# A change to a kernel

A Trainium2 kernel in raw Bass. Each change is traced through the code before it is run; then its result is given, and at the end why.

## The kernel

This version passes the check below. Parts that the changes do not touch are left out, as marked.

~~~python
import math
from collections import namedtuple
from contextlib import ExitStack, contextmanager
import concourse.bass as bass
from concourse import mybir
ACT = mybir.ActivationFunctionType
ALU = mybir.AluOpType
AXX = mybir.AxisListType.X
F32 = mybir.dt.float32
U8 = mybir.dt.uint8
BF16 = mybir.dt.bfloat16
B_ALL = 32
P = 128
NB = 8
# ... lines 15 to 22 left out
def sublayer(nc, names):
    with ExitStack() as ctx:
# ... lines 25 to 33 left out
        for v in nums[1:] + [None]:
            if v is None or v != prev + 1:
                nc.gpsimd.sem_clear(range(first, prev + 1))
# ... lines 37 to 54 left out
def dve_ln_apply(nc, dve, E, s, k, src, dst, scale=None, shift=None):
# ... lines 56 to 70 left out
def dve_layernorm(nc, dve, E, s, k, src, dst, scale=None, shift=None):
# ... lines 72 to 75 left out
def act_layernorm(nc, act, E, s, k):
    act.wait_ge(s.ln_var, k + 1)
    nc.scalar.activation(E.ln_std[k % 8][:], E.ln_mv[k % 8][:, :, 1], ACT.Sqrt,
                         bias=E.eps5[:]).then_inc(s.ln_std, 1)
def act_rstd(nc, act, E, s, k):
    act.wait_ge(s.ln_var, k + 1)
    nc.scalar.activation(E.ln_std[k % 8][:], E.ln_mv[k % 8][:, :, 1], ACT.Ln, bias=E.eps5[:]).then_inc(s.ln_std, 1)
# ... lines 83 to 104 left out
    E.x_all = t("x_res", [P, B_ALL, P]); E.ctx_all = t("ctx_T", [DC, B_ALL, L])
    E.vmask_all = t("vmask8", [P, B_ALL, L], U8); E.tmask_all = t("tmask8", [P, B_ALL], U8)
    E.act_warm = t("act_warm", [P, 1])
    E.ln_stats = [t(f"ln_stats{i}", [P, GB, 6]) for i in range(8)]
    E.ln_mv = [t(f"ln_mv{i}", [P, GB, 2]) for i in range(8)]
    E.ln_std = [t(f"ln_std{i}", [P, GB]) for i in range(8)]
    E.ln_rstd = [t(f"ln_rstd{i}", [P, GB]) for i in range(8)]
    E.ps = ctx.enter_context(nc.psum_tensor("banks", [P, 8, 512], F32))
    def scratch(c):
        return lambda n, s: c.enter_context(nc.sbuf_tensor(f"{n}_{nc.next_id()}", s, F32))
    E.scratch = scratch
def l0_attn(nc, E):
    W, PS = E.w, E.ps
    NB = B_ALL
    H, D, DV, VK = 32, 32, 8, 16
    K = P + VK
    BV = H * 32
    SHIFT = [p if p % 16 >= 8 else p + 8 for p in range(32)]
    NJ = H * D // P
# ... lines 124 to 132 left out
    FIRST = ["X", "K0", "Q0", "V", "K1", "Q1", "K2", "Q2", "K3", "Q3"]
    def due(n):
        return [(item, n // NPR + 1) for item in TAKE[n % NPR]] if n // NPR + 1 < NP else []
    with sublayer(nc, "cst vkc one xt_ps xt kq_ps raw flip0 flip1 cosm sinm rot v_ps v s_ps mx sub_a sub ex pt_ps pt z_ps shuf lnz rz zt o_ps res" + LN) as (s, ctx):
# ... lines 137 to 175 left out
        with nc.Block() as block:
# ... lines 177 to 279 left out
            def _(act):
                nc.scalar.preload_act_table_set(EXP_LN)
                def take(item, p):
# ... lines 283 to 298 left out
                    bias = W.bq if a else W.bk
                    for jj in range(2):
                        ins = nc.scalar.activation(RAW[:, q % 2, a, jj, :], bank[:, jj * PTOK:(jj + 1) * PTOK], ACT.Identity,
                                                   bias=bias[:, 2 * r + jj:2 * r + jj + 1])
# ... lines 303 to 355 left out
            def _(dve):
# ... lines 357 to 394 left out
                def spread(m):
                    dve.wait_ge(s.z_ps, 2 * m + 2)
                    nc.vector.stream_shuffle(RZ[:, m % 2], z_of(m), SHIFT).then_inc(s.shuf, 1)
# ... lines 398 to 425 left out
def l0_xattn(nc, E, prefetch=()):
    W, PS = E.w, E.ps
    H, D = 8, 64
    NJ = H * D // P
# ... lines 430 to 433 left out
    with sublayer(nc, "xt_ps xt u_ps ua ud vz pz rb s_ps mx sub ex sm rz nm pt_ps pt zt_ps zt o_ps res w_ld" + LN) as (s, ctx):
# ... lines 435 to 449 left out
        def done(eng, u):
            if u % 2 == 0:
                eng.wait_ge(s.ua, u // 2 + 1)
            else:
                eng.wait_ge(s.ud, u // 2 + 1)
# ... lines 455 to 605 left out
def moe(nc, E, kind, prefetch=(), store=None):
    W, PS = E.w, E.ps
    NB = B_ALL
# ... lines 609 to 615 left out
    NPAIR = NG // 2
# ... lines 617 to 628 left out
        gp, k = divmod(u, S)
# ... lines 630 to 642 left out
    with sublayer(nc, "rm_stats rm_var rm_m2 rm_ms rm_std rm_rstd tn two xt_ps xt cn cn_ps cn_row lg_ps lg lgz m8 m8m rep sel sub ex "
# ... lines 644 to 679 left out
        with nc.Block() as block:
            @block.tensor
            def _(pe):
# ... lines 683 to 738 left out
                def down(u):
# ... lines 740 to 752 left out
                    if kind == "silu":
                        w2 = [W.sd[:] if e == NE else W.w2[:, e, :]]
                    else:
                        w2 = [W.w2[:, e, j, :] for j in range(hb)]
# ... lines 757 to 769 left out
                def bias(gp):
                    for g in (2 * gp, 2 * gp + 1):
                        pe.wait_ge(s.wtT, g + 1)
                        side_free(pe, f"B{g}")
                        for b in range(GB):
                            ins = nc.tensor.matmul(side(f"B{g}")[:, b * P:(b + 1) * P], WTT[:, g % 2, b * P:(b + 1) * P], W.b2, start=True, stop=True)
                        ins.then_inc(s.b2_ps, 1)
# ... lines 777 to 807 left out
            def _(act):
                def root(gp):
                    act.wait_ge(s.rm_ms, gp + 1)
                    nc.scalar.activation(std[:, gp % 2], ms[:, gp % 2], ACT.Ln, bias=eps[:]).then_inc(s.rm_std, 1)
# ... lines 812 to 834 left out
                def final_root(gp):
                    act.wait_ge(s.f_var, gp + 1)
                    nc.scalar.activation(FLV[:], FMV[:, :, 1], ACT.Ln, bias=E.eps5[:]).then_inc(s.f_ln, 1)
# ... lines 838 to 869 left out
                for u, (e, g) in enumerate(units):
                    if u >= 2 and kind in ("gelu", "silu"):
                        act.wait_ge(s.y_ps, u - 1)
                    if kind == "gelu":
                        for j in range(4):
                            act.wait_ge(s.h_ps, first[u] + j + 1)
                            ins = nc.scalar.activation(HT[:, u % 2, j, :], PS[:, (first[u] + j) % 4, :], ACT.Gelu,
                                                       bias=W.b1[:, e, j:j + 1]).then_inc(s.act_done, 1)
# ... lines 878 to 970 left out
            def _(dve):
# ... lines 972 to 1038 left out
                def share(gp):
# ... lines 1040 to 1048 left out
                    nc.vector.tensor_reduce(DEN[:], SX[:] if kind == "swiglu" else EX[:], AXX, ALU.add).then_inc(s.den, 1)
# ... lines 1050 to 1121 left out
                if kind == "swiglu":
                    nc.vector.tensor_copy(b1p[:], W.b1[:, :, 0, :])
                    nc.vector.tensor_scalar(b1lin[:], W.b1[:, :, 1, :], 1.0, None, ALU.add).then_inc(s.b1, 1)
                    dve.wait_ge(s.b1, 1)
# ... lines 1126 to 1172 left out
                dve.wait_ge(s.f_rs, NPAIR)
# ... lines 1174 to 1179 left out
SORTED = 8 * ROWS + 8 * P
ROW = 132
RESULTS = 2 * ROWS + (2 * B_ALL + 8) * P
def routed(nc, E, kind, rows, results, prefetch=(), store=None):
    W, PS = E.w, E.ps
    NB = B_ALL
# ... lines 1186 to 1188 left out
    NPAIR = NB // PB
    rms = kind in ("swiglu", "gated")
    K = 1 if kind == "gated" else 2
    NT = K * NB + NE - 1
    hb = {"swiglu": 2, "gelu": 4, "gated": 2}[kind]
    UP = 4 * P
    B1 = 4 if K == 2 else 0
    FIRST = UP + B1
    STAGED = FIRST + hb * P
    eps = {"swiglu": E.eps5, "gated": E.eps6}.get(kind)
    DOWN_SCALE = 1.0 / SLOPE if kind == "swiglu" else 1.0
    R = E.x
    LD, WB, ST, HELD = 8, 4, 4, 8
    FAR = float(1 << 20)
    copies = {"gated": {"act": (0, STAGED)}, "gelu": {"pool": (0, FIRST), "dve": (FIRST, STAGED)},
              "swiglu": {"act": (0, FIRST), "pool": (FIRST, STAGED)}}[kind]
    with sublayer(nc, "rm_stats rm_var rm_m2 rm_ms rm_std rm_rstd src xt_ps xt cn cn_ps cn_row lg_ps lg m8 m8m rep sel sub ex selx den rden wt "
# ... lines 1206 to 1221 left out
        BASE = sb("BASE", [P, NPAIR + 1, NE]); POS = sb("POS", [P, PB, NE]); IND = sb("IND", [P, PB, NE])
# ... lines 1223 to 1225 left out
        GE = sb("GE", [P, NT, NE]); GS = sb("GS", [P, NT, NE]); EJ = sb("EJ", [P, NT]); RW = sb("RW", [P, NT])
        LIM = sb("LIM", [P, NT]); AWAY = sb("AWAY", [P, NT]); DUMP = sb("DUMP", [P, NT])
        EJI = typed("EJI", [P, NT], mybir.dt.int32); RWI = typed("RWI", [P, NT], mybir.dt.int32)
        XR = sb("XR", [P, LD, ROW]); WR = sb("WR", [P, WB, STAGED]); XC = sb("XC", [P, 2, P]); HT = sb("HT", [P, 2, hb, P])
        T1 = sb("T1", [P, 2, 2, P]); T2 = sb("T2", [P, 2, 2, P]); T3 = sb("T3", [P, 2, 2, P])
        Y = sb("Y", [P, ST, P]); DST = typed("DST", [P, ST], mybir.dt.uint32)
        FST = sb("FST", [P, 2, GB, 6]); FMV = sb("FMV", [P, 2, GB, 2]); FLV = sb("FLV", [P, 2, GB]); FRS = sb("FRS", [P, 2, GB]); FNM = sb("FNM", [P, 2, GB])
# ... lines 1233 to 1238 stand in the diff
            return PS[:, g % 2, :]
        def logit_bank(gp):
            return PS[:, 2 + gp % 2, 0:PB * NE]
# ... lines 1242 to 1249 left out
        def held(eng, table, j, top):
            n = min(HELD, NT - j)
            regs = [eng.alloc_register(f"held{nc.next_id()}") for _ in range(n)]
            eng.load(regs, table[0:1, j:j + n])
            return [eng.snap(r, donate=True, min_val=0, max_val=top) for r in regs]
        def expert(e, part):
            return W.wall.rearrange("p e n -> p (e n)")[:, bass.ds(e * STAGED + part[0], part[1] - part[0])]
        def staged(eng, j):
            for who, sem in (("act", s.copy_act), ("pool", s.copy_pool), ("dve", s.copy_dve)):
                if who in copies:
                    eng.wait_ge(sem, j + 1)
        with nc.Block() as block:
            @block.tensor
            def _(pe):
# ... lines 1264 to 1289 left out
                def spread(gp):
                    pe.wait_ge(s.wt, gp + 1)
                    for g in (2 * gp, 2 * gp + 1):
                        if g >= 1:
                            pe.wait_ge(s.wtt, g)
                        for b in range(GB):
                            ins = nc.tensor.transpose(PS[0:NE, 6, b * P:(b + 1) * P], WT[:, gp % 2, (g % 2) * GB + b, :], E.ident)
                        ins.then_inc(s.wt_ps, 1)
                def bias(gp):
                    for g in (2 * gp, 2 * gp + 1):
                        pe.wait_ge(s.wtt, g + 1)
                        if g >= 1:
                            pe.wait_ge(s.base, g)
                        for b in range(GB):
                            ins = nc.tensor.matmul(PS[:, 7, b * P:(b + 1) * P], WTT[:, g % 2, b * P:(b + 1) * P], W.b2, start=True, stop=True)
                        ins.then_inc(s.b2_ps, 1)
# ... lines 1306 to 1334 left out
                pe.wait_ge(s.const, 2)
                for gp in range(NPAIR):
                    if gp + 1 < NPAIR:
                        turn(gp + 1)
# ... lines 1339 to 1347 stand in the diff
                for j in range(NT + 2):
                    if j < NT:
                        turn_rows(j)
                    if 1 <= j <= NT:
# ... lines 1352 to 1354 left out
            @block.sync
            def _(sp):
                for dst, part in prefetch:
# ... lines 1358 to 1364 stand in the diff
                        sp.wait_ge(s.dst, j - LD + 1)
                        if K == 2:
                            sp.wait_ge(s.y_sb, j - LD + 1)
                    sp.dma_start(XR[:, j % LD, :], rows[bass.ds(at[j % HELD], P), :]).then_inc(loads[j % LD], 16)
# ... lines 1369 to 1375 stand in the diff
                if prefetch:
                    sp.wait_ge(s.w_ld, 16 * len(prefetch))
                if store is not None:
# ... lines 1379 to 1383 left out
            def _(act):
                def root(gp):
                    act.wait_ge(s.rm_ms, gp + 1)
                    nc.scalar.activation(std[:, gp % 2], ms[:, gp % 2], ACT.Ln, bias=eps[:]).then_inc(s.rm_std, 1)
# ... lines 1388 to 1416 left out
                def columns_of_weights(gp):
                    for g in (2 * gp, 2 * gp + 1):
                        act.wait_ge(s.wt_ps, g + 1)
                        if g >= 2:
                            act.wait_ge(s.b2_ps, g - 1)
                        nc.scalar.copy(WTT[:, g % 2, :], PS[0:NE, 6, :]).then_inc(s.wtt, 1)
# ... lines 1423 to 1432 left out
                def bend(j):
# ... lines 1434 to 1438 left out
                    elif kind == "gelu":
                        if j >= 2:
                            act.wait_ge(s.y_ps, j - 1)
                        for c in range(4):
                            act.wait_ge(s.h_ps, 2 * j + 1 + c // 2)
                            ins = nc.scalar.activation(HT[:, j % 2, c, :], up_bank(j, c // 2)[:, (c % 2) * P:(c % 2 + 1) * P], ACT.Gelu,
                                                       bias=WR[:, j % WB, UP + c:UP + c + 1])
# ... lines 1446 to 1448 left out
                        if j >= 2:
                            act.wait_ge(s.hid, j - 1)
                        nc.scalar.activation(T2[:, j % 2], T1[:, j % 2], ACT.Silu, scale=SLOPE).then_inc(s.h_act, 1)
# ... lines 1452 to 1458 stand in the diff
                    nc.scalar.activation(FLV[:, g % 2], FMV[:, g % 2, :, 1], ACT.Ln, bias=E.eps5[:]).then_inc(s.f_ln, 1)
                    act.wait_ge(s.f_ln, g + 1)
                    nc.scalar.activation(FRS[:, g % 2], FLV[:, g % 2], ACT.Exp, scale=-0.5).then_inc(s.f_rs, 1)
                def final_apply(g):
                    act.wait_ge(s.f_nm, g + 1)
                    for b in range(GB):
                        x = E.x[:, g * GB + b, :]
                        ins = nc.scalar.activation(x, x, ACT.Identity, bias=FNM[:, g % 2, b:b + 1], scale=FRS[:, g % 2, b:b + 1])
# ... lines 1467 to 1472 left out
                for gp in range(NPAIR):
                    if gp + 1 < NPAIR:
                        if rms:
                            root(gp + 1)
                        source(gp + 1)
                    if K == 2:
# ... lines 1479 to 1486 stand in the diff
                for j in range(NT + 2):
                    if "act" in copies and j < NT:
                        if j % HELD == 0:
                            es = held(nc.scalar, EJI, j, NE - 1)
                        stage(j, es[j % HELD])
                    if rms and j < NT:
                        columns(j)
                    if 1 <= j <= NT:
                        bend(j - 1)
                    if kind == "swiglu" and j >= 2:
# ... lines 1497 to 1504 left out
            def _(pool):
                def move(gp):
# ... lines 1507 to 1512 left out
                    for i in range(PB):
                        t = gp * PB + i
                        for k in range(K):
                            nc.gpsimd.indirect_dma_start(out=rows, out_offset=bass.IndirectOffsetOnAxis(ap=IDX[:, k, t:t + 1], axis=0),
                                                         in_=SRC[:, t, k, :], in_offset=None,
                                                         bounds_check=SORTED - 1, oob_is_err=False).then_inc(E.moved, 16)
# ... lines 1519 to 1523 left out
                def send(j):
                    pool.wait_ge(s.dst, j + 1)
                    pool.wait_ge(s.y_sb, j + 1)
                    nc.gpsimd.indirect_dma_start(out=results, out_offset=bass.IndirectOffsetOnAxis(ap=DST[:, j % ST:j % ST + 1], axis=0),
                                                 in_=Y[:, j % ST, :], in_offset=None,
                                                 bounds_check=RESULTS - 1, oob_is_err=False).then_inc(stored[j % ST], 16)
# ... lines 1530 to 1547 left out
            def _(dve):
# ... lines 1549 to 1591 left out
                def share(gp):
# ... lines 1593 to 1596 left out
                    nc.vector.tensor_reduce(DEN[:], SX[:] if kind == "swiglu" else EX[:], AXX, ALU.add).then_inc(s.den, 1)
# ... lines 1598 to 1646 left out
                def table():
                    dve.wait_ge(s.total, NPAIR)
                    nc.vector.tensor_tensor(CNT[:], BASE[:, NPAIR, :], E.ebase, ALU.subtract).then_inc(s.cnt, 1)
# ... lines 1650 to 1659 left out
                    nc.vector.tensor_tensor(GE[:], bc(E.tileno[:, 0:NT].unsqueeze(2), [P, NT, NE]), bc(UPTO[:].unsqueeze(1), [P, NT, NE]),
# ... lines 1661 to 1663 left out
                    nc.vector.tensor_tensor(GS[:], GE[:], bc(STEP[:].unsqueeze(1), [P, NT, NE]), ALU.mult).then_inc(s.gs, 1)
# ... lines 1665 to 1670 left out
                    nc.vector.scalar_tensor_tensor(RW[:], E.tileno[:, 0:NT], float(P), RW[:], ALU.mult, ALU.add).then_inc(s.row, 1)
# ... lines 1672 to 1675 left out
                def padding():
# ... lines 1677 to 1685 left out
                    nc.vector.tensor_tensor(GS[:], GE[:], bc(DIFF[:].unsqueeze(1), [P, NT, NE]), ALU.mult).then_inc(s.gd, 1)
# ... lines 1687 to 1689 left out
                    nc.vector.scalar_tensor_tensor(LIM[:], E.tileno[:, 0:NT], -float(P), LIM[:], ALU.mult, ALU.add).then_inc(s.lim1, 1)
                    dve.wait_ge(s.lim1, 1)
                    nc.vector.tensor_scalar(LIM[:], LIM[:], VEND[:, 0:1], E.part[:, 0:1], ALU.add, ALU.is_le).then_inc(s.lim, 1)
                    dve.wait_ge(s.lim, 1)
                    nc.vector.tensor_scalar(AWAY[:], LIM[:], FAR, None, ALU.mult).then_inc(s.far, 1)
# ... lines 1695 to 1701 stand in the diff
                    dve.wait_ge(s.t_ps, j + 1)
                    if j >= 2:
                        dve.wait_ge(s.h_ps, 2 * (j - 1))
# ... lines 1705 to 1710 left out
                def clip(j):
                    b1 = WR[:, j % WB, UP:FIRST]
# ... lines 1713 to 1716 left out
                    for c in range(2):
                        ins = nc.vector.tensor_scalar(T1[:, j % 2, c, :], up_bank(j, 0)[:, c * P:(c + 1) * P], b1[:, c:c + 1], 7.0, ALU.add, ALU.min)
                    ins.then_inc(s.h_clip, 1)
                    dve.wait_ge(s.h_ps, 2 * j + 2)
                    for c in range(2):
                        ins = nc.vector.tensor_scalar(T3[:, j % 2, c, :], up_bank(j, 1)[:, c * P:(c + 1) * P], b1[:, 2 + c:3 + c], 8.0, ALU.add, ALU.min)
# ... lines 1723 to 1731 left out
                    else:
                        dve.wait_ge(s.h_clip, 2 * j + 2)
                        nc.vector.scalar_tensor_tensor(HT[:, j % 2], T3[:, j % 2], -6.0, T2[:, j % 2], ALU.max, ALU.mult).then_inc(s.hid, 1)
# ... lines 1735 to 1741 stand in the diff
                        nc.vector.tensor_copy(Y[:, j % ST, :], down_bank(j)).then_inc(s.y_sb, 1)
                def combine(g):
                    if K == 1:
                        dve.wait_ge(fetched[g], 16)
# ... lines 1746 to 1778 left out
                nc.vector.tensor_scalar(DUMP[:], E.tileno[:, 0:NT], float(P), E.part[:, 0:1], ALU.mult, ALU.add).then_inc(s.const, 1)
# ... lines 1780 to 1784 left out
                if kind == "swiglu":
                    lin = W.wall[:, :, UP + 2:UP + 4]
# ... lines 1787 to 1793 left out
                for gp in range(NPAIR):
                    pick(gp)
                    slots(gp)
                    if rms and gp + 2 < NPAIR:
# ... lines 1798 to 1801 left out
                if K == 2:
                    base(NPAIR - 1)
                padding()
                dve.wait_ge(s.far, 1)
                for j in range(NT + 3):
                    if j < NT:
# ... lines 1808 to 1813 left out
                    if 1 <= j <= NT:
                        if kind == "swiglu":
# ... lines 1816 to 1819 left out
                    if j >= 2 and j - 2 < NT and kind != "swiglu":
                        rows_out(j - 2)
                for g in range(NG + 1):
                    if g < NG:
                        combine(g)
# ... lines 1825 to 1833 stand in the diff
def l1_attn(nc, E):
    W, PS = E.w, E.ps
    H, D = 16, 8
    NG = B_ALL // GB
    KW = P + 1
    NW = P + H
    with sublayer(nc, "xt_ps xt q_ps k_ps v_ps mq rq kb mk eq ek qf kf v one kv_ps ks kvd n_ps den rz zn zt_ps zt o_ps rb res nb" + LN) as (s, ctx):
# ... lines 1841 to 1848 left out
        with nc.Block() as block:
# ... lines 1850 to 1915 left out
            def _(act):
                nc.scalar.preload_act_table_set(EXP_LN)
                act.wait_ge(s.nb, 1)
                for i in range(-1, NG + 2):
# ... lines 1920 to 1931 left out
                    if g < NG:
# ... lines 1933 to 1935 left out
                        nc.scalar.activation(EQ[:, g % 2, :], bank_q, ACT.Relu, scale=-1.0, bias=NB_Q[:]).then_inc(s.mq, 1)
                        if g >= 2:
                            act.wait_ge(s.n_ps, g - 1)
                        nc.scalar.activation(QF[:, g % 2, :], bank_q, ACT.Relu, bias=W.bq).then_inc(s.rq, 1)
# ... lines 1940 to 2023 left out
def xattn16(nc, E, prefetch=()):
    W, PS = E.w, E.ps
    NB = B_ALL
# ... lines 2027 to 2032 left out
    with sublayer(nc, "xt_ps xt k_ps k kd v_ps v one q_ps q s_ps mx sub ex sm rz nm pt_ps pt z_ps zt o_ps rb res w_ld" + LN) as (s, ctx):
# ... lines 2034 to 2061 left out
        with nc.Block() as block:
# ... lines 2063 to 2137 left out
            def _(act):
                nc.scalar.preload_act_table_set(EXP_LN)
                def unit(g, u):
# ... lines 2141 to 2146 left out
                    elif u == 1:
# ... lines 2148 to 2150 left out
                        nc.scalar.activation(KT[:, g % 2].rearrange("p b l -> p (b l)"), bank[:, 0:CG], ACT.Identity, bias=W.bk).then_inc(s.k, 1)
                    elif u == 3:
# ... lines 2153 to 2155 left out
                        nc.scalar.activation(QT[:, g % 2, :], bank, ACT.Identity, bias=W.bq).then_inc(s.q, 1)
# ... lines 2157 to 2255 left out
def gla(nc, E):
    W, PS = E.w, E.ps
    NG = B_ALL // GB
    D, C, NJ = 64, 64, 8
# ... lines 2260 to 2273 left out
    with sublayer(nc, "pair st var lnv rs nm xn xt gb u eg lg lm sq1 sq2 c1 c2 ss1 ss2 ssm lss rn n1 n2 va exs kqd rt dece dec t1 t2 qdt at s1 "
                      "o1 ot res") as (s, ctx):
        sb = E.scratch(ctx)
        ST = sb("ST", [P, GB, 6]); MV = sb("MV", [P, GB, 2]); LV = sb("LV", [P, GB]); RS = sb("RS", [P, GB]); NM = sb("NM", [P, GB])
# ... lines 2278 to 2284 left out
        def rows(k):
# ... lines 2286 to 2293 left out
        def ready(eng, u):
            eng.wait_ge(s.pair, POS[u] + 1)
        def freed(eng, n, t):
            if n == "X":
                eng.wait_ge(s.xt, t + 1)
            elif n == "G":
                eng.wait_ge(s.gb, t + 1)
            elif n == "K1":
                eng.wait_ge(s.c1, t + 1)
            elif n == "K2":
                eng.wait_ge(s.c2, t + 1)
            elif n == "V":
                eng.wait_ge(s.va, t + 1)
            elif n == "T1":
                eng.wait_ge(s.t1, t + 1)
            elif n == "T2":
                eng.wait_ge(s.t2, t + 1)
            elif n == "ES":
                eng.wait_ge(s.exs, t + 1)
            elif n == "DF":
                eng.wait_ge(s.dece, t + 1)
            elif n == "SC":
                eng.wait_ge(s.at, t + 1)
            elif n == "QS":
                eng.wait_ge(s.qdt, t + 1)
                eng.wait_ge(s.s1, t + 1)
            elif n == "O":
                eng.wait_ge(s.ot, t + 1)
            else:
                eng.wait_ge(s.res, t + 1)
        with nc.Block() as block:
# ... lines 2325 to 2405 left out
            def _(act):
                nc.scalar.preload_act_table_set(EXP_LN)
                for n, t in ORDER:
# ... lines 2409 to 2411 left out
                    if n == "ap":
                        act.wait_ge(s.var, t + 1)
                        nc.scalar.activation(LV[:], MV[:, :, 1], ACT.Ln, bias=E.eps5[:]).then_inc(s.lnv, 1)
# ... lines 2415 to 2422 left out
                    elif n == "X":
# ... lines 2424 to 2426 left out
                        nc.scalar.activation(XT[:, p], pr[:, 0:GT], ACT.Identity, bias=W.ln1b, scale=W.ln1w).then_inc(s.xt, 1)
# ... lines 2428 to 2455 left out
                    elif n == "l":
                        act.wait_ge(s.eg, t + 1)
                        nc.scalar.activation(LA[:, p], LA[:, p], ACT.Ln, bias=E.one[:]).then_inc(s.lg, 1)
# ... lines 2459 to 2461 left out
                    elif n == "r":
# ... lines 2463 to 2465 left out
                        nc.scalar.activation(RN[:, p], SS[:, p], ACT.Exp, scale=-0.5, bias=E.ln2_20[:]).then_inc(s.rn, 1)
# ... lines 2467 to 2585 left out
def l2_tail(nc, E, A, M, u_dram, fo_dram):
# ... lines 2587 to 2604 left out
    with sublayer(nc, "st_a var_a ln_a rs_a nm_a xn st_o var_o ln_o rs_o nm_o ex_ st_i var_i ln_i rs_i nm_i xi "
# ... lines 2606 to 2608 left out
        ST = sb("ST", [P, 3, 2, GB, 6]); MV = sb("MV", [P, 3, 2, GB, 2]); LV = sb("LV", [P, 3, 2, GB])
        RS = sb("RS", [P, 3, 2, GB]); NM = sb("NM", [P, 3, 2, GB])
# ... lines 2611 to 2625 left out
        def freed(eng, n, t):
            if n == "TX":
                eng.wait_ge(s.xt, t + 1)
            elif n == "TE":
                eng.wait_ge(s.xe, t + 1)
            elif n == "K":
                eng.wait_ge(s.k, t + 1)
            elif n == "V":
                eng.wait_ge(s.v, t + 1)
            elif n == "Q":
                eng.wait_ge(s.q, t + 1)
            elif n == "H":
                eng.wait_ge(s.hid, t + 1)
            elif n == "Y":
                eng.wait_ge(s.res, t + 1)
            elif n == "A":
                eng.wait_ge(s.at, t + 1)
            elif n == "C":
                eng.wait_ge(s.ct, t + 1)
            else:
                eng.wait_ge(s.fc, t + 1)
        with nc.Block() as block:
# ... lines 2648 to 2734 left out
            def _(act):
                def root(kind, g):
                    c, _, var, lnv, rs, _ = ln[kind]
                    act.wait_ge(var, g + 1)
                    nc.scalar.activation(LV[:, c, g % 2], MV[:, c, g % 2, :, 1], ACT.Ln, bias=E.eps5[:]).then_inc(lnv, 1)
# ... lines 2740 to 2747 left out
                for i in range(-3, NG + 1):
                    if 0 <= i + 2 < NG:
# ... lines 2750 to 2753 left out
                        nc.scalar.activation(XT[:], bank("TX", g), ACT.Identity, bias=A.ln2b, scale=A.ln2w).then_inc(s.xt, 1)
                        for j in range(NH):
# ... lines 2756 to 2758 left out
                            nc.scalar.activation(HT[:, j, :], bank("H", NH * g + j), ACT.Gelu, bias=A.fb1[:, j:j + 1]).then_inc(s.hid, 1)
# ... lines 2760 to 2936 left out
def s4d_kernel(nc, E, k_dram, prefetch=()):
    W, PS = E.w, E.ps
    NA, NJ = 8, 16
    NT = NJ + 2 * NA
    HD = P // 2
    DB = 512 // NJ
    with sublayer(nc, "dt dta ph0 ph kk kr r1 r2 rc er era si q1 q2 q3 q4 q5 q6 sin1 exp1 prod pq z m1 m2 g0 g k_ps ks0 ks1 zero k_st w_ld") as (s, ctx):
# ... lines 2944 to 2952 left out
        with nc.Block() as block:
# ... lines 2954 to 2991 left out
            def _(dve):
# ... lines 2993 to 3054 left out
                def factors(h):
# ... lines 3056 to 3062 left out
                    v.tensor_tensor(G[:, h], PH[:, h, :, NJ + NA:NT], bc(QC[:, at].unsqueeze(2), part), ALU.mult).then_inc(s.m2, 1)
# ... lines 3064 to 3162 left out
def l2_close(nc, E, fo_dram, prefetch):
# ... lines 3164 to 3172 left out
    with sublayer(nc, "in0 in1 in2 fb m1 m2 st_a var_a ln_a rs_a nm_a xn tx xt h_ps hid y_ps rb xb res st_o var_o ln_o rs_o nm_o po g1 g2 "
# ... lines 3174 to 3177 left out
        ST = sb("ST", [P, 3, GB, 6]); MV = sb("MV", [P, 3, GB, 2]); LV = sb("LV", [P, 3, GB]); RS = sb("RS", [P, 3, GB]); NM = sb("NM", [P, 3, GB])
# ... lines 3179 to 3181 left out
        with nc.Block() as block:
# ... lines 3183 to 3219 left out
            def _(act):
                def root(c, g, var, lnv, rs):
                    act.wait_ge(var, g + 1)
                    nc.scalar.activation(LV[:, c], MV[:, c, :, 1], ACT.Ln, bias=E.eps5[:]).then_inc(lnv, 1)
                    act.wait_ge(lnv, g + 1)
                    nc.scalar.activation(RS[:, c], LV[:, c], ACT.Exp, scale=-0.5).then_inc(rs, 1)
                for i in range(NG + 3):
# ... lines 3227 to 3237 left out
                    if i < NG:
# ... lines 3239 to 3247 left out
                        nc.scalar.activation(XT[:], bank("TX", g), ACT.Identity, bias=W.ln2b, scale=W.ln2w).then_inc(s.xt, 1)
                        for j in range(NH):
# ... lines 3250 to 3252 left out
                            nc.scalar.activation(HT[:, j, :], bank("H", NH * g + j), ACT.Gelu, bias=W.fb1[:, j:j + 1]).then_inc(s.hid, 1)
# ... lines 3254 to 3339 left out
def l3_attn(nc, E):
# ... lines 3341 to 3343 left out
    with sublayer(nc, "xt_ps xt q_ps q k_ps k v_ps v one s_ps mx sub ex pt_ps pt z_ps rz res" + LN) as (s, ctx):
# ... lines 3345 to 3349 left out
        with nc.Block() as block:
# ... lines 3351 to 3404 left out
            def _(act):
                nc.scalar.preload_act_table_set(EXP_LN)
                for i in range(-1, NG + 2):
# ... lines 3408 to 3419 left out
                    if g < NG:
# ... lines 3421 to 3423 left out
                        nc.scalar.activation(QT[:, g % 2, :], bank_q, ACT.Identity, bias=W.bq).then_inc(s.q, 1)
                        act.wait_ge(s.k_ps, g + 1)
                        nc.scalar.activation(KT[:, g % 2, :], bank_k, ACT.Identity, bias=W.bk).then_inc(s.k, 1)
# ... lines 3427 to 3492 left out
def decoder(nc, dram, out):
    with ExitStack() as top:
        E = Environment()
        E.weights = {}
# ... lines 3497 to 3502 stand in the diff
        fo_dram = scratch_dram("film_dram", [P, B_ALL, 2 * P])
        sorted_rows = scratch_dram("sorted_rows", [SORTED, ROW])
        expert_results = scratch_dram("expert_results", [RESULTS, P])
# ... lines 3506 to 3511 left out
        def place(layers, at, end=REGION, own=None, own_keys=()):
# ... lines 3513 to 3542 left out
        E.ident, E.ones_row, E.eps5, E.eps6, E.one = c["ident"], c["ones_row"], c["eps5"], c["eps6"], c["one"]
        E.ln2_20, E.headmask, E.flip, E.mask4 = c["ln2_20"], c["headmask"], c["flip"], c["mask4"]
        E.before, E.ebase, E.tileno, E.part, E.rowno = c["before"], c["ebase"], c["tileno"], c["part"], c["rowno"]
        c, later = consts(top, "a_")
        E.blockmask = c["blockmask"]
        E.gla_sum, E.gla_after, E.gla_upto, E.gla_tril = c["gla_sum"], c["gla_after"], c["gla_upto"], c["gla_tril"]
        def run(layer, fn, **kw):
            E.w = E.weights[layer]
            fn(nc, E, **kw)
# ... lines 3552 to 3557 left out
        later += place(["l0_xattn", "l0_ffn", "l1_attn"], 0)
        with ExitStack() as first:
# ... lines 3560 to 3564 left out
            with ExitStack() as pre:
# ... lines 3566 to 3575 left out
                run("s4d", s4d_kernel, k_dram=k_dram, prefetch=ready + later)
            whole()
            run("l0_attn", l0_attn)
        l1_cross = place(["l1_xattn"], 10253)
        def chunks(name, *stages):
            with ExitStack() as bufs:
                E.r = bufs.enter_context(nc.sbuf_tensor("r_" + name, [P, NB, P], F32))
                E.xt = bufs.enter_context(nc.sbuf_tensor("xt_" + name, [P, NB * P], F32))
                for i in range(PASSES):
                    at = chunk(i)
                    for layer, fn, kw in stages:
                        run(layer, fn, **kw(i))
            whole()
        block_of = lambda a, n: a[n * ZROWS:(n + 1) * ZROWS].rearrange("(p q) d -> p (q d)", q=8)
# ... lines 3590 to 3596 stand in the diff
        E.r_all = region[:, RESID:RESID + B_ALL * P].rearrange("p (b d) -> p b d", b=B_ALL)
        run("l2_attn", gla)
        l2_tail(nc, E, E.weights["l2_attn"], E.weights["l2_mix"], u_dram, fo_dram)
        E.y_all = region[:, REGION - B_ALL * P:REGION].rearrange("p (b d) -> p b d", b=B_ALL)
        close, experts = place(["l2_ffw"], 0), place(["l2_ffn"], FFW, REGION - B_ALL * P)
        s4d_conv(nc, E, k_dram, u_dram, close)
        run("l2_ffw", l2_close, fo_dram=fo_dram, prefetch=experts)
        run("l2_ffn", l2_ffn, prefetch=place(["l3_attn", "l3_xattn"], REGION - B_ALL * P))
        run("l3_attn", l3_attn)
        run("l3_xattn", l3_xattn, prefetch=place(["l3_ffn"], 0, 10542))
        run("l3_ffn", l3_ffn, store=out, rows=sorted_rows, results=expert_results)
def layout(i):
    import numpy as np
    col = lambda v: v.reshape(-1, 1)
    row = lambda v: v.reshape(1, -1)
    rep = lambda v: np.broadcast_to(v.reshape(1, -1), (P, v.size))
    split = lambda w: w.reshape(w.shape[0] // P, P, w.shape[1]).transpose(1, 0, 2)
    esplit = lambda w: w.reshape(w.shape[0], w.shape[1] // P, P, w.shape[2]).transpose(2, 0, 1, 3)
# ... lines 3615 to 3620 left out
    for n in "QK":
        l0["w" + n.lower()] = g("W_" + n).transpose(1, 0, 2).reshape(P, 1024)
        l0["b" + n.lower()] = g("b_" + n).reshape(8, P).T
    heads = np.array([8 * r + 4 * a + h for r in range(4) for h in range(4) for a in range(2)])
    perm = (heads[:, None] * 8 + np.arange(8)[None]).reshape(-1)
    vk = g("virtual_k").reshape(16, 8, 4, 32).transpose(2, 3, 1, 0)
    v = g("virtual_v")[:, :, 0].reshape(16, 32, 8)[:, heads].reshape(16, 4, 8, 8)
    vv = np.zeros((8, 16, 4, 8, 2, 8), np.float32)
# ... lines 3629 to 3631 left out
    wo = np.zeros((4, 8, 2, 8, P), np.float32)
    wo[:, :, 0] = g("W_O")[:, 0, :][perm].reshape(4, 8, 8, P)
    put("l0_attn", **l0, wv=g("W_V")[:, :, 0].T[:, perm], bv=rep(g("b_V").reshape(-1)[perm]), wo=wo.reshape(4, P, P).transpose(1, 0, 2),
        vk=vk.reshape(P, 8, 16), vv=vv.reshape(P, 4, P))
    g = lambda n: i["L0_xattn_" + n]
# ... lines 3637 to 3644 stand in the diff
    put("l1_xattn", wq=g("w_q"), wk=g("w_k"), wv=g("w_v"), wo=g("w_o"), bq=col(g("b_q")), bk=col(g("b_k")), bv=rep(g("b_v")), bo=rep(g("b_o")))
    g = lambda n: i["L1_ffn_" + n]
    put("l1_ffn", gw=np.concatenate([g("router_w"), g("shared_gate_w")], 1), w1=g("w1").transpose(1, 0, 2), w2=g("w2").transpose(1, 0, 2),
        sgu=g("shared_gate_up"), sd=g("shared_down"))
    g = lambda n: i["L2_attn_" + n]
    halves = lambda w: w.reshape(-1, 8, 2, 64).transpose(0, 2, 1, 3).reshape(-1, 1024)
    put("l2_attn", wq=halves(g("Wq")), wk=halves(g("Wk")), wv=halves(g("Wv")), wg=halves(g("Wg")), bg=rep(halves(g("bg"))), wo=split(g("Wo")),
        ln1w=col(g("ln1_w")), ln1b=col(g("ln1_b")),
        ln2w=col(g("ln2_w")), ln2b=col(g("ln2_b")), fw1=g("W1"), fb1=g("b1").reshape(4, P).T, fw2=split(g("W2")), fb2=rep(g("b2")))
    g = lambda n: i["L2_xattn_" + n]
    put("l2_mix", wq=g("Wq"), wk=g("Wk"), wv=g("Wv"), wf=np.concatenate([g("W_film_in"), g("W_film_out")], 1),
        bf=rep(np.concatenate([g("b_film_in"), g("b_film_out")])), gin=rep(g("g_norm_in")), bin=rep(g("b_norm_in")),
        mg=np.broadcast_to(g("mod_gate").reshape(1, 1), (P, 1)))
    twice = lambda w: np.tile(w.T, (2, 1))
    put("s4d", log_dt=rep(g("log_dt")), a_re=twice(g("A_re")), a_im=twice(g("A_im")), c_re=twice(g("C_re")), c_im=twice(g("C_im")), dskip=row(g("D_skip")))
    put("l2_ffw", ln2w=col(g("g_ffn")), ln2b=col(g("b_ffn")), gout=rep(g("g_norm_out")), bout=rep(g("b_norm_out")),
        fw1=g("W1"), fb1=g("b1").reshape(4, P).T, fw2=split(g("W2")), fb2=rep(g("b2")))
    g = lambda n: i["L2_ffn_" + n]
    put("l2_ffn", gw=g("Wg"), w1=g("W1").transpose(1, 0, 2), b1=g("b1").reshape(8, 4, P).transpose(2, 0, 1), w2=esplit(g("W2")), b2=g("b2"))
# ... lines 3664 to 3668 left out
    put("l3_ffn", scale=col(g("scale")), gw=g("centroids").T,
        wall=np.concatenate([g("up_w").transpose(1, 0, 2), esplit(g("down_w")).reshape(P, 8, 2 * P)], 2))
    d["x"] = i["x"].transpose(1, 0, 2)
    d["ctxT"] = i["ctx_768"].transpose(2, 0, 1)
    d["vmask"] = np.broadcast_to(i["mask_BxS2_bf1"].view(np.uint8)[None], (P, B_ALL, L))
    d["tmask"] = i["mask_BxS_bf1"].view(np.uint8).T
    d["zeros"] = np.zeros((ZROWS, ROW), np.float32)
    return {k: np.ascontiguousarray(a) for k, a in d.items()} | shape_constants()
def shape_constants():
    import numpy as np
    f = np.float32
    p, q = np.arange(P)[:, None], np.arange(P)[None]
    full = lambda v: np.full((P, 1), v, f)
    c = {"c_ident": np.eye(P, dtype=f), "c_ones_row": np.ones((1, P), f), "c_eps5": full(1e-5), "c_eps6": full(1e-6),
         "c_one": full(1), "c_ln2_20": full(20 * np.log(2)),
         "c_headmask": (p // 8 == np.arange(16)[None]).astype(f), "a_blockmask": (p // 8 == q // 8).astype(f),
         "k_times": np.broadcast_to(np.concatenate([np.arange(16), np.arange(0, P, 16), np.arange(0, P, 16)]).astype(f), (P, 32)).copy(),
# ... lines 3686 to 3720 left out
~~~

## The check

Each version is built for the chip and then run in the instruction-level simulator with its race detector on. The run must end, and the outputs must be finite and agree with the reference within bounds. A version can fail by a data race, a semaphore race, a deadlock, NaN or inf, wrong values, a read of memory that it has not written, or a refusal by the build. The simulator fills memory that was never written with NaN and refuses most reads of bytes that still belong to an earlier tile. The race detector takes semaphore waits and drains, with what follows from them, as order. Queue order serves between TensorE's matmuls and transposes, except in the row-tile case below; on another engine it does not order a compute instruction's write after an earlier compute instruction's read, whatever the distance. It also counts as data races, when nothing orders them, two engines on one PSUM bank and 32-partition quadrant, reads included; two matmuls from different row tiles of one tiling mode into one bank and quadrant; and two Pool instructions in which different Q7 cores both read or both write the same 16 partitions, the cores being counted from each operand's start partition. A wait on an engine's compute instruction covers its earlier compute instructions. Most reads of SBUF or PSUM bytes last written under another tensor's name are refused, padding included.

## Change 1, to the kernel above

~~~diff
--- before.py
+++ after.py
@@ -1233,6 +1233,9 @@
         loads = (s.ld0, s.ld1, s.ld2, s.ld3, s.ld4, s.ld5, s.ld6, s.ld7)
         fetched = (s.g0, s.g1, s.g2, s.g3, s.g4, s.g5, s.g6, s.g7)
         stored = E.stored
+        MOVED, SENT = E.moved_before, E.stored_before
+        def sent(eng, o, n):
+            eng.wait_ge(stored[o], SENT[o] + 16 * n)
         def rows_of(g):
             return slice(g * GB, (g + 1) * GB)
         def turn_bank(g):
@@ -1339,9 +1342,12 @@
                     ranks(gp)
                     if gp + 1 < NPAIR:
                         logits(gp + 1)
-                    if K == 2:
-                        spread(gp)
-                        bias(gp)
+                    if K == 2 and gp:
+                        spread(gp - 1)
+                        bias(gp - 1)
+                if K == 2:
+                    spread(NPAIR - 1)
+                    bias(NPAIR - 1)
                 pe.wait_ge(s.total, NPAIR)
                 if K == 2:
                     pe.wait_ge(s.base, NG)
@@ -1358,7 +1364,7 @@
                     sp.dma_start(dst, part).then_inc(s.w_ld, 16)
                 sp.wait_ge(s.tab, 1)
                 at = held(nc.sync, RWI, 0, SORTED - P)
-                sp.wait_ge(E.moved, 16 * K * NB)
+                sp.wait_ge(E.moved, MOVED + 16 * K * NB)
                 for j in range(NT):
                     if j >= LD:
                         sp.wait_ge(s.t_ps, j - LD + 1)
@@ -1369,7 +1375,7 @@
                     if (j + 1) % HELD == 0 and j + 1 < NT:
                         at = held(nc.sync, RWI, j + 1, SORTED - P)
                 for o in range(ST):
-                    sp.wait_ge(stored[o], 16 * len(range(o, NT, ST)))
+                    sent(sp, o, len(range(o, NT, ST)))
                 took = results[0:K * ROWS].rearrange("(k p t) d -> p k (t d)", k=K, p=P)
                 for g in range(NG):
                     sp.dma_start(G[:, g], took[:, :, g * GT:(g + 1) * GT]).then_inc(fetched[g], 16)
@@ -1452,7 +1458,7 @@
                 def rows_out(j):
                     act.wait_ge(s.y_ps, j + 1)
                     if j >= ST:
-                        act.wait_ge(stored[j % ST], 16 * (j // ST))
+                        sent(act, j % ST, j // ST)
                     nc.scalar.activation(Y[:, j % ST, :], down_bank(j), ACT.Identity, scale=XR[:, j % LD, P + 1:P + 2]).then_inc(s.y_sb, 1)
                 def final_root(g):
                     act.wait_ge(s.f_var, g + 1)
@@ -1479,8 +1485,10 @@
                         soften(gp)
                     if gp + 1 < NPAIR:
                         take(gp + 1)
-                    if K == 2:
-                        columns_of_weights(gp)
+                    if K == 2 and gp:
+                        columns_of_weights(gp - 1)
+                if K == 2:
+                    columns_of_weights(NPAIR - 1)
                 act_table(nc, E, ACT.Gelu if kind == "gelu" else ACT.Silu)
                 if "act" in copies:
                     act.wait_ge(s.tab, 1)
@@ -1695,7 +1703,7 @@
                 def destination(j):
                     dve.wait_ge(loads[j % LD], 16 * (j // LD + 1))
                     if j >= ST:
-                        dve.wait_ge(stored[j % ST], 16 * (j // ST))
+                        sent(dve, j % ST, j // ST)
                     nc.vector.tensor_scalar(DST[:, j % ST:j % ST + 1], XR[:, j % LD, P:P + 1], AWAY[:, j:j + 1], DUMP[:, j:j + 1],
                                             ALU.add, ALU.min).then_inc(s.dst, 1)
                 def columns(j):
@@ -1735,7 +1743,7 @@
                 def rows_out(j):
                     dve.wait_ge(s.y_ps, j + 1)
                     if j >= ST:
-                        dve.wait_ge(stored[j % ST], 16 * (j // ST))
+                        sent(dve, j % ST, j // ST)
                     if K == 2:
                         nc.vector.tensor_scalar(Y[:, j % ST, :], down_bank(j), XR[:, j % LD, P + 1:P + 2], None, ALU.mult).then_inc(s.y_sb, 1)
                     else:
@@ -1825,9 +1833,9 @@
                         final_stats(g)
                     if g >= 1:
                         final_shift(g - 1)
-        for h in (E.moved, *E.stored):
-            nc.gpsimd.sem_clear(range(h.num, h.num + 1))
-def l0_ffn(nc, E, **kw): moe(nc, E, "swiglu", **kw)
+    E.moved_before = MOVED + 16 * K * NB
+    E.stored_before = [n + 16 * len(range(o, NT, ST)) for o, n in enumerate(SENT)]
+def l0_ffn(nc, E, **kw): routed(nc, E, "swiglu", **kw)
 def l1_ffn(nc, E, **kw): moe(nc, E, "silu", **kw)
 def l2_ffn(nc, E, **kw): moe(nc, E, "gelu", **kw)
 def l3_ffn(nc, E, **kw): routed(nc, E, "gated", **kw)
@@ -3497,6 +3505,7 @@
         alloc_common(nc, top, E)
         E.moved = top.enter_context(nc.semaphore("moved"))
         E.stored = [top.enter_context(nc.semaphore(f"stored{o}")) for o in range(4)]
+        E.moved_before, E.stored_before = 0, [0] * 4
         scratch_dram = lambda n, shape: nc.dram_tensor(n, shape, F32, kind="Internal").ap()
         k_dram = scratch_dram("s4d_k_dram", [P, 2 * P])
         u_dram = scratch_dram("s4d_u_dram", [P, B_ALL, P])
@@ -3590,7 +3599,7 @@
         clean = [(block_of(sorted_rows, n), block_of(dram["zeros"], 0)) for n in range(SORTED // ZROWS)]
         nothing = lambda i: {}
         chunks("a", ("l0_xattn", l0_xattn, lambda i: {"prefetch": (list(l1_cross) if i == 0 else []) + clean[i::PASSES]}))
-        run("l0_ffn", l0_ffn)
+        run("l0_ffn", l0_ffn, rows=sorted_rows, results=expert_results)
         run("l1_attn", l1_attn)
         run("l1_xattn", l1_xattn, prefetch=place(["l2_attn"], 0, RESID) + place(["l1_ffn"], RESID, 10253) + place(["l2_mix"], 11908))
         run("l1_ffn", l1_ffn)
@@ -3637,8 +3646,9 @@
     put("l0_xattn", wq=g("Wq"), wk=g("Wk"), wv=g("Wv"), wo=split(g("Wo")), bo=rep(g("bo")))
     g = lambda n: i["L0_ffn_" + n]
     put("l0_ffn", scale=col(g("norm_scale")), gw=g("gate_w"), gb=rep(g("gate_b")),
-        w1=g("mlp1_w").reshape(8, P, 256, 2).transpose(1, 0, 3, 2), b1=g("mlp1_b").reshape(8, 2, P, 2).transpose(2, 0, 3, 1),
-        w2=esplit(g("mlp2_w")), b2=g("mlp2_b"))
+        b2=g("mlp2_b"),
+        wall=np.concatenate([g("mlp1_w").reshape(8, P, 256, 2).transpose(1, 0, 3, 2).reshape(P, 8, 512),
+                             g("mlp1_b").reshape(8, 2, P, 2).transpose(2, 0, 3, 1).reshape(P, 8, 4), esplit(g("mlp2_w")).reshape(P, 8, 2 * P)], 2))
     g = lambda n: i["L1_attn_" + n]
     put("l1_attn", wq=g("Wq").T, wk=g("Wk").T, wv=g("Wv").T, wo=g("Wo").T, bq=col(g("bq")), bk=rep(g("bk")), bv=rep(g("bv")), bo=rep(g("bo")))
     g = lambda n: i["L1_xattn_" + n]
~~~

### Trace

1. The hunks in order.
 - `routed`: new `MOVED`, `SENT` and helper `sent`, an offset wait on `stored[o]`.
 - PE router loop: `spread` and `bias` run one pair late, plus a tail call. Touches banks 6 and 7, `WT`, `WTT`, `wt_ps`, `b2_ps`.
 - SP: the waits on `E.moved` and `stored` gain offsets.
 - ACT `rows_out`: offset wait. `columns_of_weights` runs one pair late plus a tail.
 - DVE `destination` and `rows_out`: offset waits.
 - End of `routed`: the clears of `E.moved` and `E.stored` go and the running totals are saved. `l0_ffn` moves from `moe` to `routed`.
 - `decoder`: totals start at 0, and `rows` and `results` are passed for layer 0.
 - `layout`: `w1`, `b1`, `w2` become `wall`; `b2` stays.

2. Semaphore totals. Layer 0 has K = 2, NB = 32, NT = 2*32 + NE - 1 = 71 (NE = 8). `MOVED` = 0, and SP waits 16*2*32 = 1024. Pool issues 64 scatters of 16 each, which is 1024. Layer 3 starts from 1024 with K = 1 and waits 1024 + 512 = 1536. The wait asks for the full total, so no subset of in-flight DMAs can meet it.

3. Stored totals. For NT = 71, slots 0, 1, 2 get 18 stores (288) and slot 3 gets 17 (272). `len(range(3, 71, 4))` is 17, so `E.stored_before` = [288, 288, 288, 272]. Layer 3 has NT = 39, and its first wait on slot 0, at j = 4, is 288 + 16 = 304. SP waited for every store in layer 0 before fetching results, so nothing late can add to layer 3's counts. The save stands after the `with`, and `SENT`, `NT` and `ST` are still function locals. The layer-0 list is replaced, not mutated.

4. Can two stores on one slot be in flight together? `send(j)` waits `y_sb` j + 1. `rows_out(j)` first waits for store j - 4 through `sent(…, j // ST)`. At j = 4 that is 16, at j = 70 it is slot 2 with 16*17 = 272. One store per semaphore is outstanding, which satisfies the Trainium skill's DMA page on waiting for full multiples of 16.

5. The delayed PE calls at trip 0: `turn(1)`, `ranks(0)`, `logits(1)`, nothing more. Trip 1: `turn(2)`, `ranks(1)`, `logits(2)`, `spread(0)`, `bias(0)`. `spread(0)` waits `wt` ≥ 1. For g = 0 it transposes into bank 6; for g = 1 it waits `wtt` ≥ 1. ACT reaches `columns_of_weights(0)` in its own trip 1, after `take(2)`. `logits(2)` may need `take(2)`, and it precedes the copy on ACT, so there is no cycle there. ACT g = 0 waits `wt_ps` 1 and copies; PE then does g = 1. `bias(0)` waits `wtt` 1 and 2.

6. Middle trip, pair 7 (g = 14, 15). ACT waits `b2_ps` ≥ 13 at g = 14 and ≥ 14 at g = 15. Both come from `bias(6)` or earlier, which PE issued before `spread(7)`. `bias(7)` waits `base` ≥ 14 before g = 14, and `base` ≥ 15 before g = 15, supplied by DVE's first half of `base(7)`. The last pair is handled by the tail calls on both PE and ACT, and DVE already ends with `base(NPAIR - 1)`. Every pair is called once on each engine.

7. Does DVE wait too early for the delayed bias? The printed tail `base(NPAIR - 1)` after the loop shows that DVE runs `base` one pair behind. The in-loop call stands in left-out lines 1798 to 1801. With `base(gp - 1)` at the end of trip gp, DVE has done `pick(gp)` and `slots(gp)`, which feed `ranks(gp)` and `wt`. ACT's `root(gp + 1)` needs the stats issued one DVE trip earlier, since the guard is `gp + 2 < NPAIR`. PE can therefore reach `bias(gp - 1)`, and the circle stays open.

8. Is `WT[:, gp % 2]` overwritten before the late transpose? Pair gp reuses the half of pair gp - 2. PE reads that half in trip gp - 1. DVE's `base(gp - 2)`, under the offset of step 7, waits for `bias(gp - 2)`, which is after that transpose and before DVE's trip gp. The write in `share` itself is left out, but this chain orders it.

9. PSUM banks 6 and 7. The transposes into 6 wait `wtt` ≥ g, so ACT's previous read is complete. The matmuls into 7 wait `base` ≥ g. Before the expert phase PE waits `base` ≥ `NG`, reached only after every ACT copy and DVE read. The skill's PSUM page makes any two engines on a bank and quadrant an error; these waits separate them.

10. Layer 0's expert phase. `XR[:, j % LD]` is reloaded after `t_ps`, `dst` and, for K = 2, `y_sb` of j - 8. The scale operand read by ACT `rows_out` is covered by `y_sb`. `Y` waits on its store, and `DST` waits on the same slot. ACT reads PSUM and writes SBUF, which is legal. `y_sb` gets its layer-0 increments from ACT only, since the DVE call is guarded by `kind != "swiglu"`.

11. DRAM contents. The `clean` copies zero `sorted_rows` during layer 0's cross attention, and their prefetch precedes `l0_ffn`. Layer 3 then finds layer-0 rows in its padding instead of zeros. Can they reach the output? `AWAY` is `FAR` for rows past the count, and `DST = min(index + AWAY, DUMP)` sends them to the dump rows. The stale values are finite and rows do not mix in a matmul whose columns are tokens. `RESULTS` has 2*ROWS + 72*128 rows, which holds 71 dump tiles.

12. Weight layout. `mlp1_w` becomes 512 columns: 256 gate, then 256 linear, matching UP = 512. The bias gives [gate0, gate1, lin0, lin1], which `b1[:, c]` and `b1[:, 2 + c]` read. `mlp2_w` adds 256, total 772 = STAGED. The total with `b2` equals the old one, so `place` offsets need not move. Linear minimum 8.0 and maximum -6.0 match clip plus one, with `lin` raised at UP + 2.

13. SBUF space. K = 2 raises the source rows and the tables, but several sizes and the region constants are left out, so no total can be formed. The width of `tileno` (71 needed) is left out too.

14. Weighing. The riskiest new access is the late transpose of `WT`, closed by the `base` chain behind `b2_ps`. The counts balance across both uses of the shared semaphores. No printed line leads to a failure; the remaining risk is unseen space and table widths. The forecast is a pass.

Verdict before the run: it passes the check (chance of passing: 73 in 100).

### Result

The version passed the check.

## Why change 1 passed

A near version failed with a semaphore race:

~~~text
SemaphoreRace: Pool (I-50247) drains, which waits for semaphore $100 moved to reach 1536, the software DGE's count for the DMAs it queued on it, but the semaphore is at 512 after being decremented or cleared without a dma_reset: on hardware Pool is still waiting (dma_reset the semaphore before clearing it).
~~~

From that version to this one (the hunks that bear on the fault; 3 others are left out):

~~~diff
--- before.py
+++ after.py
@@ -1234,4 +1234,7 @@
         fetched = (s.g0, s.g1, s.g2, s.g3, s.g4, s.g5, s.g6, s.g7)
         stored = E.stored
+        MOVED, SENT = E.moved_before, E.stored_before
+        def sent(eng, o, n):
+            eng.wait_ge(stored[o], SENT[o] + 16 * n)
         def rows_of(g):
             return slice(g * GB, (g + 1) * GB)
@@ -1456,5 +1459,5 @@
                     act.wait_ge(s.y_ps, j + 1)
                     if j >= ST:
-                        act.wait_ge(stored[j % ST], 16 * (j // ST))
+                        sent(act, j % ST, j // ST)
                     nc.scalar.activation(Y[:, j % ST, :], down_bank(j), ACT.Identity, scale=XR[:, j % LD, P + 1:P + 2]).then_inc(s.y_sb, 1)
                 def final_root(g):
@@ -1701,5 +1704,5 @@
                     dve.wait_ge(loads[j % LD], 16 * (j // LD + 1))
                     if j >= ST:
-                        dve.wait_ge(stored[j % ST], 16 * (j // ST))
+                        sent(dve, j % ST, j // ST)
                     nc.vector.tensor_scalar(DST[:, j % ST:j % ST + 1], XR[:, j % LD, P:P + 1], AWAY[:, j:j + 1], DUMP[:, j:j + 1],
                                             ALU.add, ALU.min).then_inc(s.dst, 1)
@@ -1741,5 +1744,5 @@
                     dve.wait_ge(s.y_ps, j + 1)
                     if j >= ST:
-                        dve.wait_ge(stored[j % ST], 16 * (j // ST))
+                        sent(dve, j % ST, j // ST)
                     if K == 2:
                         nc.vector.tensor_scalar(Y[:, j % ST, :], down_bank(j), XR[:, j % LD, P + 1:P + 2], None, ALU.mult).then_inc(s.y_sb, 1)
@@ -3503,4 +3506,5 @@
         E.moved = top.enter_context(nc.semaphore("moved"))
         E.stored = [top.enter_context(nc.semaphore(f"stored{o}")) for o in range(4)]
+        E.moved_before, E.stored_before = 0, [0] * 4
         scratch_dram = lambda n, shape: nc.dram_tensor(n, shape, F32, kind="Internal").ap()
         k_dram = scratch_dram("s4d_k_dram", [P, 2 * P])
~~~

The change makes `routed` run twice, for layer 0 and for layer 3, on the same semaphores `E.moved` and `E.stored`, whose DMAs Pool queues through software descriptor generation. The place most likely to break is the boundary between the two uses.

The passing version never lowers them. It drops `nc.gpsimd.sem_clear(range(h.num, h.num + 1))` and carries totals instead: `E.moved_before = MOVED + 16 * K * NB` and `E.stored_before = [...]`. Layer 0 scatters 64 times, so `moved` ends at 1024. Layer 3 adds 32 scatters, and SP waits `MOVED + 16 * K * NB` = 1536.

The near version still cleared the semaphore between the uses: its message says so and its printed waits carry no offset, though the hunk with the clear is not among those shown. The message gives the rule: the software DGE's count for the queued DMAs goes on to 1536, while the semaphore, cleared after layer 0 without a `dma_reset`, holds 512, layer 3's share alone. A Pool drain then waits for 1536 and is never satisfied. 1024 + 512 = 1536 matches the code exactly. Before the change, `moved` and `stored` served one `routed` call, so no later DMA was counted on top of a cleared value.

The delayed `spread`, `bias` and `columns_of_weights` stand in both versions, outside the lines that differ.

The trace in hindsight. The forecast was right. Steps 2 and 3 decided it: 1024, 1536, [288, 288, 288, 272] and the 304 wait recount correctly. They justified the offsets by wait values and did not name the drain's count, the reason the clears had to go. Step 4's 16*17 = 272 for slot 2 at j = 70 is right. Step 12's 772 and step 11's 71 dump tiles hold. Step 6 is false in its pair: `fetched` has eight semaphores for the `NG` groups and each pair holds two groups, so `NPAIR` is 4, and there is no pair 7 and no g = 14 or 15. Its wait pattern holds for the pairs that exist, for instance pair 2 with g = 4 and 5, so the conclusion stands. Steps 7 and 8 rested on left-out lines for the in-loop `base` call and the `WT` write; NE = 8 and the width of `tileno` in steps 2 and 13 were also not printed where defined. The pass settles the doubts on space, table width and the `WT` reuse for the build and simulator. A run on a chip: not run.

To carry over. When a block that queues software-DGE DMAs on a shared semaphore becomes one that runs more than once, check whether the semaphore is cleared between uses without a `dma_reset`, and whether every wait carries the earlier total if it is not.
